# A change to a kernel

A Trainium2 kernel in raw Bass. Each change is traced through the code before it is run; then its result is given, and at the end why.

## The inputs

From the reference program:

~~~python
kernel_name = 'mk_prb_d1_jaxref_r8_12c2d6'
~~~

The reference program's inputs, by name, type and shape:

~~~text
L0_attn_hidden_states: float32 [4, 512, 512]
L0_attn_Wq: float32 [4096, 512]
L0_attn_Wk: float32 [1024, 512]
L0_attn_Wv: float32 [1024, 512]
L0_attn_Wo: float32 [512, 4096]
L0_attn_Wg: float32 [4096, 512]
L0_attn_Win: float32 [32, 512]
L0_attn_dt_bias: float32 [32]
L0_attn_A_log_bias: float32 [32]
L0_attn_gnorm_w: float32 [128]
L0_ffn_router_w: float32 [512, 16]
L0_ffn_router_b: float32 [16]
L0_ffn_router_bias: float32 [16]
L0_ffn_ew1: float32 [16, 512, 128]
L0_ffn_eb1: float32 [16, 128]
L0_ffn_ew2: float32 [16, 512, 128]
L0_ffn_eb2: float32 [16, 128]
L0_ffn_ew3: float32 [16, 128, 512]
L0_ffn_eb3: float32 [16, 512]
L0_ffn_sw1: float32 [512, 256]
L0_ffn_sb1: float32 [256]
L0_ffn_sw2: float32 [512, 256]
L0_ffn_sb2: float32 [256]
L0_ffn_sw3: float32 [256, 512]
L0_ffn_sb3: float32 [512]
~~~

## The kernel

This version passes the check below. Parts that the changes do not touch are left out, as marked.

~~~python
from contextlib import ExitStack
import numpy as np
import concourse.bass as bass
from concourse import mybir
F32 = mybir.dt.float32
F32R = mybir.dt.float32r
I32 = mybir.dt.int32
ALU = mybir.AluOpType
ACT = mybir.ActivationFunctionType
AX = mybir.AxisListType
P = 128
HID = 512
KC = HID // P
H, KV, D = 32, 8, 128
HG = H // KV
B, L = 4, 512
NCH = L // P
HALVES = 2
ROWS = B // HALVES
NT = ROWS * NCH
NTA = HALVES * NT
TOK = NT * P
E, GROUPS = 16, 4
# ... lines 24 to 27 left out
LN_EPS = 1e-5
# ... lines 29 to 35 stand in the diff
XQ = 6
CONSTS = 15
CONST_DMAS = 10
RT = E + E * E + MT
def build(nc, x, order, wq, wg, wkv, wo, wlog, dtb, alog, gnw, rb, rbias, ws1, wm, brow, b1, b2, rtab, cos, sin,
          gdram, xnd, xts, coefd, rld, bdram, slotmap, part, osd, out):
    ctx = ExitStack()
    with ctx:
        place = {}
        def sb(name, shape, dt=F32):
# ... lines 46 to 48 left out
        def as_f32(name):
            offset, shape = place[name]
            return nc.alloc_sbuf_tensor_at(name + "_f32", shape, F32, offset=offset)
        def pb(name):
            return ctx.enter_context(nc.psum_tensor(name, [P, 512], F32))
        gate = sb("gate", [P, HG, 512])
        yb = sb("yb", [P, NCH, 512])
# ... lines 56 to 61 left out
        coef = sb("coef", [P, 4, NT, H])
# ... lines 63 to 74 left out
        wgh = sb("wgh", [P, KC, 512], F32R)
        wgl = sb("wgl", [P, KC, 512], F32R)
        woh = sb("woh", [P, HG, 512], F32R)
        wol = sb("wol", [P, HG, 512], F32R)
        wkvh = sb("wkvh", [P, KC, 256], F32R)
        wkvl = sb("wkvl", [P, KC, 256], F32R)
        stage = sb("stage", [P, 2, 512])
        qh = sb("qh", [P, HG, 512], F32R)
        ql = sb("ql", [P, HG, 512], F32R)
        kh = sb("kh", [P, 512], F32R)
        kl = sb("kl", [P, 512], F32R)
        knh = sb("knh", [P, 3, P], F32R)
        knl = sb("knl", [P, 3, P], F32R)
        vh = sb("vh", [P, 512], F32R)
# ... lines 89 to 91 left out
        t2 = sb("t2", [P, 2, 512])
        y2 = sb("y2", [P, 512])
        rs = sb("rs", [P, NCH, 512])
        zh = sb("zh", [P, 512], F32R)
        zl = sb("zl", [P, 512], F32R)
        gbc = sb("gbc", [P, 2, 512])
        gm = sb("gm", [P, 2, 512])
        wfh = sb("wfh", [P, 512], F32R)
        wfl = sb("wfl", [P, 512], F32R)
        st = sb("st", [P, 512])
        sth = sb("sth", [P, 512], F32R)
        stl = sb("stl", [P, 512], F32R)
        vwh = sb("vwh", [P, 512], F32R)
        vwl = sb("vwl", [P, 512], F32R)
        cosb = sb("cosb", [P, 512])
        sinb = sb("sinb", [P, 512])
        ones = sb("ones", [P, P])
        ident = sb("ident", [P, P])
        upper = sb("upper", [P, P])
# ... lines 111 to 113 left out
        dtbb = sb("dtbb", [P, H])
        nA = sb("nA", [P, H])
        rbb = sb("rbb", [P, E])
# ... lines 117 to 120 left out
        rstd = sb("rstd", [P, NTA])
        lneps = sb("lneps", [P, 1])
        rmseps = sb("rmseps", [P, 1])
        one = sb("one", [P, 1])
        def flat(t):
# ... lines 126 to 140 stand in the diff
        shift = zhf[:, 192:192 + NTA]
# ... lines 142 to 154 stand in the diff
            return gate[:, t - NT, :] if t < NT + 4 else yb[:, t - NT - 4, :]
        def xt_group(g):
            if g < NT // 4:
                ts = slice(g * L, (g + 1) * L)
# ... lines 159 to 192 left out
        HH = [kh[:], vh[:], zh[:], wfh[:]]
        HL = [kl[:], vl[:], zl[:], wfl[:]]
        FW = [(wqfh, wqfl), (wgfh, wgfl)]
# ... lines 196 to 216 left out
        PJ = [pb("PJ0"), pb("PJ1")]
        SC, TR, YI, YE, CS, OU = [pb(n) for n in ("SC", "TR", "YI", "YE", "CS", "OU")]
        LG = [SC, YI]
        TB = [PJ[0], PJ[1], OU, YE]
# ... lines 221 to 224 left out
        DN = [[OU, YE, YI, SC], [YI, SC, YI, SC]]
        MX, MU, MH, MO = [PJ[0], PJ[1]], [TR, CS], SC, [OU, YE]
        def sem(name):
            return ctx.enter_context(nc.semaphore(name))
        per_step = dict(
            proj=10, tr=2, score=4, cstate=3, yinter=3, yintra=4, ssq=4, oproj=4,
            vraw=1, ropehi=5, vhi=1, knhi=1, dec=4, expg=3, vwhi=3, whi=4, sthi=3, tanh=4, ysq=4, ssqc=4,
            rsln=1, rms=1, zhi=4,
            coef=1, roperd=5, rope=5, q3lo=1, knlo=1, wsc=4, wlo=4, vwlo=3, stt=3, stlo=3, yt=3, y=4, gated=4, u=4, z=4, accd=4,
            ropelo=4, vlo=1, gmask=4, zlo=4,
        )
        LAGGED = {"oproj", "rsln", "rms", "zhi", "z", "accd", "zlo"}
        S = {k: sem("s_" + k) for k in per_step}
        const_in = sem("const_in")
# ... lines 239 to 248 left out
        wsplit_lo = sem("wsplit_lo")
        gb_in = [sem("gb_in0"), sem("gb_in1")]
        g_out = sem("g_out")
        dseq = sem("dve_chain")
        aseq = sem("act_chain")
# ... lines 254 to 256 left out
        xt_made = sem("xt_made")
# ... lines 258 to 264 stand in the diff
        lt_copied = sem("lt_copied")
        wl_hi = sem("wl_hi")
        wl_lo = sem("wl_lo")
        logits = sem("logits")
        to_act = sem("to_act")
        to_dve = sem("to_dve")
        g_made = sem("g_made")
        cums = sem("cums")
        gcum_made = sem("gcum_made")
        gtr = sem("gtr")
# ... lines 275 to 281 stand in the diff
        rtb_in = sem("rtb_in")
# ... lines 283 to 299 left out
        u_hi = sem("u_hi")
# ... lines 301 to 307 stand in the diff
        m3_hi = sem("m3_hi")
        m3_lo = sem("m3_lo")
# ... lines 310 to 319 left out
        m_dn = sem("m_dn")
# ... lines 321 to 347 left out
        def hold(eng, semaphore, count):
            eng.wait_ge(semaphore, count)
            eng.sem_inc(passed, 1)
        def wkvflat(t, j):
            return t[:, 2 * j:2 * j + 2, :].rearrange("p a b -> p (a b)")
# ... lines 353 to 356 left out
        def z_lo(pool, at, c, hi=zh, lo=zl):
            at.wait("zhi", c + 1)
            nc.gpsimd.tensor_tensor(lo[:], yb[:, c, :], hi[:].bitcast(F32), ALU.subtract).then_inc(S["zlo"], 1)
# ... lines 360 to 371 stand in the diff
            xv = x.rearrange("h t p n -> p (h t) n")
# ... lines 373 to 385 left out
            for t in range(NTA + 1):
                if t > NT:
                    hold(sp, xt_lo, t)
                    for k in range(2):
                        w = ((qh, ql), (woh, wol))[(t - 1 - NT) // 4][k]
                        sp.dma_start(xts[k, :, t - 1 - NT, :], plain(w[:, (t - 1) % 4, :])).then_inc(
# ... lines 392 to 417 stand in the diff
                    at = At(sp, s, half)
# ... lines 419 to 431 left out
                    def att_piece(j, src):
                        piece(half, (6 + kv * 14 + j, j % 2), src)
                    def row(w, k, j):
                        return w[bass.ds(k, 1), j].rearrange("o p n -> (o p) n")
                    if b == 0:
# ... lines 437 to 454 stand in the diff
                        att_piece(4, row(wo, kv, 0))
                        att_piece(5, row(wo, kv, 1))
# ... lines 457 to 557 left out
        def _(pool):
            g = nc.gpsimd
            made = [0]
            def link(ins):
                made[0] += 1
                ins.then_inc(const_made, 1)
                pool.wait_ge(const_made, made[0])
# ... lines 565 to 592 left out
            def step(half, kv, b, first=False):
# ... lines 594 to 597 left out
                    def gmasked(c):
                        pool.wait_ge(gb_in[c % 2], (s * 2 + c // 2 + 1) * 16)
                        if c < 2:
                            at.before("wlo", c + 3)
                        else:
                            at.wait("wlo", c - 1)
                        g.tensor_tensor(gm[:, c % 2, :].rearrange("p (h i) -> p h i", h=HG),
                                        gbc[:, c % 2, :].rearrange("p (h i) -> p h i", h=HG),
                                        amask[:].unsqueeze(1).broadcast_to([P, HG, P]),
                                        ALU.add).then_inc(S["gmask"], 1)
                    def rope_lo(i, hi, lo):
                        at.wait("ropehi", i + 1)
                        g.tensor_tensor(lo, t2[:, (5 * b + i) % 2, :], hi.bitcast(F32),
                                        ALU.subtract).then_inc(S["ropelo"], 1)
                    def v_lo():
                        at.wait("vhi", 1)
                        g.tensor_tensor(vl[:], vf[:], vh[:].bitcast(F32), ALU.subtract).then_inc(S["vlo"], 1)
                    def weight_lo(i):
                        if b == 0:
                            w_lo(i, wgh[:, i, :], wgl[:, i, :])
                        else:
                            w_lo(4 + i, woh[:, i, :], wol[:, i, :])
# ... lines 620 to 633 stand in the diff
                        weight_lo(1)
                        gmasked(0)
                        rope_lo(0, kh[:], kl[:])
# ... lines 637 to 722 left out
        def _(act):
            a = nc.scalar
            def split_hi(half, n, hi_out):
                act.wait_ge(stg[n[1]], ((piece_base(half) + n[0] - n[1]) // 2 + 1) * 16)
                a.activation(hi_out, stage[:, n[1], 0:hi_out.shape[-1]], ACT.Copy).then_inc(wsplit_hi, 1)
            for dst, src in ((cosb[:], cos), (sinb[:], sin), (dtbb[:], dtb.partition_broadcast(P)),
                             (nA[:], alog.partition_broadcast(P)), (rbb[:], rb.partition_broadcast(P)),
                             (rbiasb[:], rbias.partition_broadcast(P)), (gn[:], gnw), (b1t[:], b1), (b2t[:], b2),
# ... lines 731 to 736 stand in the diff
                    ln_std, 1)
# ... lines 738 to 747 stand in the diff
                a.activation(xt_parts(t)[0], TB[t % 4][:].rearrange("p (k n) -> p k n", k=KC),
                             ACT.Copy).then_inc(xt_hi, 1)
# ... lines 750 to 787 stand in the diff
                at.wait("rsln", 1)
                a.activation(rs[:], rs[:], ACT.Exp, scale=-0.5).then_inc(S["rms"], 1)
# ... lines 790 to 796 left out
            def step(half, kv, b, first=False):
# ... lines 798 to 803 left out
                        def rope_hi(i, hi):
                            at.wait("rope", i + 1)
                            a.activation(hi, t2[:, (5 * b + i) % 2, :], ACT.Copy).then_inc(S["ropehi"], 1)
                        def decay(c):
                            at.wait("gmask", c + 1)
                            for h in range(HG):
                                gv = gm[:, c % 2, h * P:(h + 1) * P]
                                ins = a.activation(gv, gv, ACT.Exp, bias=head(0, c, h))
                            ins.then_inc(S["dec"], 1)
# ... lines 813 to 824 left out
                        def weight_hi(i):
                            if b == 0:
                                w_hi(i, wgh[:, i, :])
                            else:
                                w_hi(4 + i, woh[:, i, :])
# ... lines 830 to 834 left out
                        def v_hi():
                            at.wait("tr", 1)
                            a.activation(vf[:], TR[:], ACT.Copy)
                            a.activation(vh[:], TR[:], ACT.Copy).then_inc(S["vhi"], 1)
                        def kn_hi():
                            at.wait("tr", 2)
# ... lines 841 to 885 stand in the diff
                            if not first:
# ... lines 887 to 899 left out
                        for c in range(NCH):
# ... lines 901 to 904 left out
                            if c < 3:
# ... lines 906 to 913 left out
                                a.activation(sth[:], st[:], ACT.Copy).then_inc(S["sthi"], 1)
                                if b == 1:
# ... lines 916 to 921 stand in the diff
                                if c == 1 and first and half == 0:
                                    act.wait_ge(cf_out, 32)
                                a.activation(rs[:, c - 1, :], TR[:], ACT.Copy).then_inc(S["ssqc"], 1)
# ... lines 925 to 961 left out
            a.activation(sm, sm, ACT.Exp).then_inc(rexp, 1)
            h_hi(0, 1)
# ... lines 964 to 970 stand in the diff
# ... lines 971 to 974 left out
            def w12_hi(k):
# ... lines 976 to 980 left out
# ... lines 981 to 987 stand in the diff
                a.activation(mxh[k % 2], MX[k % 2][:].rearrange("p (k n) -> p k n", k=KC), ACT.Copy).then_inc(mx_hi, 1)
            def evict(i):
                act.wait_ge(m_dn, i + 1 + 4)
# ... lines 991 to 1034 left out
        def _(pe):
            def mm3(out_, a_hi, a_lo, b_hi, b_lo, first, last):
# ... lines 1037 to 1049 stand in the diff
                pe.wait_ge(xt_lo, 4 * g + 4)
# ... lines 1051 to 1056 left out
            def turn_logits(g):
                pe.wait_ge(lt_copied, g + 1)
                for i in range(4):
                    o = (g % 2 * 4 + i) * LW
                    ins = nc.tensor.transpose(LG[g // 2][:, o:o + LW], lturned[g][:, i * P:(i + 1) * P],
                                              ident[0:LW, 0:LW])
                if g % 2:
                    ins.then_inc(logits, 1)
# ... lines 1065 to 1067 left out
            for g in range(4):
                for t in (4 * g + 4, 4 * g + 5):
# ... lines 1070 to 1089 stand in the diff
                    at.wait("zlo", c + 1)
# ... lines 1091 to 1099 left out
            def step(half, kv, b, first=False):
# ... lines 1101 to 1163 left out
                        if first and half == 0:
                            turn_logits(3)
                        at.before("gated", 4)
# ... lines 1167 to 1172 stand in the diff
                        at.before("ssqc", 4)
# ... lines 1174 to 1179 stand in the diff
                        for i in range(3):
                            ins = nc.tensor.transpose(TR[:, i * P:(i + 1) * P], t2[:, (5 * b) % 2, i * P:(i + 1) * P],
                                                      ident[:])
                        ins.then_inc(S["tr"], 1)
# ... lines 1184 to 1195 stand in the diff
                            out_proj(at, 0)
                        if b == 0:
# ... lines 1198 to 1203 stand in the diff
                        for c in range(NCH):
# ... lines 1205 to 1253 left out
            def first_ups(half):
# ... lines 1255 to 1258 left out
                pe.wait_ge(wsplit_lo, shared_base(half) + 4 + 2)
                at.before("ssqc", 4)
                at.before("stt", 3)
# ... lines 1262 to 1276 stand in the diff
            flush(0)
# ... lines 1278 to 1348 left out
        def _(dve):
# ... lines 1350 to 1352 left out
            def link(ins):
                n[0] += 1
                ins.then_inc(dseq, 1)
                dve.wait_ge(dseq, n[0])
            def bc(ap, shape, axis):
                return ap.unsqueeze(axis).broadcast_to(shape)
# ... lines 1359 to 1361 left out
            def aggregate(r):
                ts = LN_GROUPS[r]
# ... lines 1364 to 1369 stand in the diff
                    ln_rstd, 1)
            def low_parts(t):
                dve.wait_ge(xt_hi, t + 1)
# ... lines 1373 to 1384 stand in the diff
                low_parts(t)
# ... lines 1386 to 1443 stand in the diff
                v.scalar_tensor_tensor(yb[:, c, :], yb[:, c, :], gn[:, 0:1], rs[:, c, :], ALU.mult,
                                       ALU.mult).then_inc(S["z"], 1)
# ... lines 1446 to 1449 left out
            def step(half, kv, b, first=False):
# ... lines 1451 to 1491 left out
                        def head_coefs():
                            v.tensor_copy(hcoef[:, b],
                                          coef[:, :, b * NCH:(b + 1) * NCH, bass.ds(kv * HG, HG)]).then_inc(S["coef"], 1)
                            at.wait("coef", 1)
                        def v_rows():
                            at.wait("proj", 2)
                            at.before("ssq", 4)
                            v.tensor_copy(y2[:], PJ[1][:]).then_inc(S["vraw"], 1)
                        def gated(c):
                            at.wait("tanh", c + 1)
# ... lines 1502 to 1526 stand in the diff
                            rope(2, 1)
# ... lines 1528 to 1542 left out
                        for c in range(NCH):
# ... lines 1544 to 1546 left out
                            v.tensor_tensor(wfl[:], gm[:, c % 2, :], wfh[:].bitcast(F32),
                                            ALU.subtract).then_inc(S["wlo"], 1)
                            if c < 3:
                                if half == 1 and c == 0 and b == 1:
# ... lines 1551 to 1558 stand in the diff
                                at.wait("cstate", c + 1)
                                if c == 0:
                                    v.tensor_copy(st[:], CS[:]).then_inc(S["stt"], 1)
# ... lines 1562 to 1684 left out
            def route_ranks():
                link(v.tensor_tensor(prod, m12, over_picks(pos), ALU.mult))
                summed(rr, prod)
# ... lines 1688 to 1823 left out
        wg=by_group(att["Wg"], HG * D),
# ... lines 1825 to 1841 left out
    def scratch(name, shape, dt=F32):
        return nc.dram_tensor(name, shape, dt, kind="Internal").ap()
# ... lines 1844 to 1856 left out
~~~

## The check

Each version is built for the chip and then run in the instruction-level simulator with its race detector on. The run must end, and the outputs must be finite and agree with the reference within bounds. A version can fail by a data race, a semaphore race, a deadlock, NaN or inf, wrong values, a read of memory that it has not written, or a refusal by the build. The simulator fills memory that was never written with NaN and refuses most reads of bytes that still belong to an earlier tile.

## Change 1, to the kernel above

~~~diff
--- before.py
+++ after.py
@@ -29,7 +29,7 @@
 MASKED = -1e30
 LW = H + E
 STEPS = KV * ROWS
-LN_GROUPS = [slice(0, 2), slice(2, 4), slice(4, 8), slice(8, 16)]
+LN_GROUPS = [slice(0, 2), slice(2, 4), slice(4, 6), slice(6, 8), slice(8, 12), slice(12, 16)]
 HALF_PIECES = 6 + 14 * KV + 4
 SECOND_BASE = 120
 PW = 3 * 512 // 4
@@ -126,15 +126,16 @@
             return t[:].rearrange("p a b -> p (a b)")
         def plain(t):
             return t.bitcast(F32)
-        zhf, zlf, qhf, wghf, wglf, wohf, wolf, wfhf, wflf, vwhf, vwlf = [
-            as_f32(name) for name in ("zh", "zl", "qh", "wgh", "wgl", "woh", "wol", "wfh", "wfl", "vwh", "vwl")]
+        zhf, zlf, qhf, wghf, wglf, wohf, wolf, wfhf, wflf, vwhf, vwlf, khf, klf, sthf, stlf = [
+            as_f32(name) for name in ("zh", "zl", "qh", "wgh", "wgl", "woh", "wol", "wfh", "wfl", "vwh", "vwl", "kh",
+                                      "kl", "sth", "stl")]
         gflat, rflat, gmflat = flat(gate), flat(rs), flat(gm)
         wgfh, wgfl, wqfh, wqfl = flat(wgh), flat(wgl), flat(wqh), flat(wql)
-        xring = [t2[:, 0, :], t2[:, 1, :], gbc[:, 0, :], gbc[:, 1, :]]
+        xring = [t2[:, 0, :], t2[:, 1, :], gbc[:, 0, :], gbc[:, 1, :], st[:], y2[:]]
         wlh = wgfh[:, 0:KC * LW].rearrange("p (k n) -> p k n", k=KC)
         wll = wgfl[:, 0:KC * LW].rearrange("p (k n) -> p k n", k=KC)
         wlraw = rflat[:, 0:KC * LW].rearrange("p (k n) -> p k n", k=KC)
-        brraw = gmflat[0:E + 1, 0:768]
+        brraw = nc.alloc_sbuf_tensor_at("brraw", [P, 1024], F32, offset=place["vh"][0])[0:E + 1, 0:768]
         brh, brl = wgfh[0:E + 1, 1024:1792], wgfl[0:E + 1, 1024:1792]
         bst = zhf[:, 0:6 * NTA].rearrange("p (t n) -> p t n", t=NTA)
         mv = zhf[:, 128:128 + 2 * NTA].rearrange("p (t n) -> p t n", t=NTA)
@@ -142,13 +143,19 @@
         lturned = [t[0:LW, :] for t in (wfhf, wflf, vwhf, vwlf)]
         def tokens_heads(t):
             return t.rearrange("p (t n) -> p t n", t=NTA)
-        zz, ee, uu, ll = [tokens_heads(gate[:, j, :]) for j in range(4)]
-        dd, gg = [tokens_heads(yb[:, j, :]) for j in range(2)]
-        gcum = yb[:, 2, :]
+        def tokens_half(t):
+            return t.rearrange("p (t n) -> p t n", t=NT)
+        def two(t):
+            return tokens_half(t[:, 0:NT * H]), tokens_half(t[:, NT * H:2 * NT * H])
+        places = ((sthf[:], stlf[:], khf[:]), (gate[:, 0, :], gate[:, 1, :], yb[:, 0, :]))
+        zz, ee = zip(*[two(p[0]) for p in places])
+        uu, ll = zip(*[two(p[1]) for p in places])
+        dd, gg = zip(*[two(p[2]) for p in places])
+        gcum = (klf[:, 0:NT * H], yb[:, 1, 0:NT * H])
         rlog = zlf[:, 0:NTA * E].rearrange("p (t n) -> p t n", t=NTA)
-        cf = [tokens_heads(rs[:, k, :]) for k in range(4)]
         cfall = rs[:].rearrange("p k (t n) -> p k t n", t=NTA)
-        gT = gmflat[:, 0:512].rearrange("p (a b) -> p a b", a=4)
+        cf = [[tokens_half(rs[:, k, r * NT * H:(r + 1) * NT * H]) for k in range(4)] for r in range(HALVES)]
+        gT = [w.rearrange("p (a b) -> p a b", a=2) for w in (gmflat[:, 0:256], yb[:, 2, 0:256])]
         def xtile(t):
             if t < NT:
                 return acc[:, t, :]
@@ -258,7 +265,9 @@
         xt_tr = sem("xt_tr")
         xt_hi = sem("xt_hi")
         xt_lo = sem("xt_lo")
-        xn_out = [sem(f"xn_out{j}") for j in range(4)]
+        m3_in, m3_from = [sem("m3_in0"), sem("m3_in1")], 32
+        xn_out = [sem(f"xn_out{j}") for j in range(4)] + m3_in
+        xn_all = [16 * 3] * 4 + [16 * 2] * 2
         mb_in, mb_from = [sem(f"mb_in{j}") for j in range(4)], 32
         xts_out = [sem(f"xts_out{j}") for j in range(4)] + mb_in
         lt_made = sem("lt_made")
@@ -275,7 +284,7 @@
         gt_copied = sem("gt_copied")
         rl_made = sem("rl_made")
         cf_made = sem("cf_made")
-        cf_copied = sem("cf_copied")
+        wq_free = sem("wq_free")
         cf_out = sem("cf_out")
         b3_in = sem("b3_in")
         rt_in = sem("rt_in")
@@ -301,7 +310,6 @@
         u_lo = sem("u_lo")
         u_down = sem("u_down")
         u_add = sem("u_add")
-        m3_in = [sem("m3_in0"), sem("m3_in1")]
         mx_in = [sem(f"mx_in{j}") for j in range(4)]
         m12_hi = sem("m12_hi")
         m12_lo = sem("m12_lo")
@@ -360,12 +368,6 @@
         block = ctx.enter_context(nc.Block())
         @block.sync
         def _(sp):
-            for name, n in per_step.items():
-                sp.sem_inc(S[name], n)
-            sp.sem_inc(wsplit_lo, 2)
-            sp.sem_inc(m12_lo, 2)
-            sp.sem_inc(m3_lo, 2)
-            sp.sem_inc(m_dn, 4)
             def piece(half, n, src):
                 hold(sp, wsplit_lo, piece_base(half) + n[0] + 1)
                 sp.dma_start(stage[:, n[1], 0:src.shape[-1]], src).then_inc(stg[n[1]], 16)
@@ -392,26 +394,22 @@
                             xts_out[t - 1 - NT], 16)
                 if t < NTA:
                     hold(sp, xt_made, t + 1)
-                    sp.dma_start(xnd[t], xring[t % 4]).then_inc(xn_out[t % 4], 16)
-                if t in (4, 6, 8, 10):
-                    n = t // 2
+                    sp.dma_start(xnd[t], xring[t % 6]).then_inc(xn_out[t % 6], 16)
+                if t in (6, 7, 11, 12):
+                    n = {6: 2, 7: 3, 11: 4, 12: 5}[t]
                     piece(0, (n, n % 2), wq[0, n - 2])
             hold(sp, br_lo, 1)
             sp.dma_start(bdram[:, 0, :], plain(brh)).then_inc(br_out, 16)
             sp.dma_start(bdram[:, 1, :], plain(brl)).then_inc(br_out, 16)
-            def store_decays():
-                hold(sp, gt_copied, 1)
-                for a in range(HALVES):
-                    for j in range(4):
-                        sp.dma_start(gdram[a, :, j:NT:4, :], gT[j * H:(j + 1) * H, 2 * a:2 * a + 2, :]).then_inc(
-                            g_out, 16)
+            def store_decays(r):
+                hold(sp, gt_copied, r + 1)
+                for j in range(4):
+                    sp.dma_start(gdram[r, :, j:NT:4, :], gT[r][j * H:(j + 1) * H, :, :]).then_inc(g_out, 16)
+            def store_coefs():
                 hold(sp, rl_made, 1)
                 sp.dma_start(rld, rlog.rearrange("p t n -> p (t n)")).then_inc(cf_out, 16)
                 hold(sp, cf_made, 1)
                 sp.dma_start(coefd, cfall[:, :, NT:NTA, :]).then_inc(cf_out, 16)
-                hold(sp, g_out, 16 * NT)
-                for j in range(4):
-                    hold(sp, xn_out[j], 16 * 4)
             def step(half, kv, b, first=False):
                     kvn = (kv + 1) % KV
                     s = half * STEPS + kv * ROWS + b
@@ -437,18 +435,21 @@
                         att_piece(0, row(wg, kv, 0))
                         att_piece(1, row(wg, kv, 1))
                         if first and half == 0:
-                            att_piece(2, row(wg, kv, 2))
-                            att_piece(3, row(wg, kv, 3))
-                            store_decays()
+                            store_decays(0)
+                            hold(sp, g_out, 16 * 4)
+                            for done, count in zip(xn_out, xn_all):
+                                hold(sp, done, count)
                         gload(0)
                         gload(1)
                         if first and half == 1:
                             hold(sp, u_add, 8)
                             sp.dma_start(part.rearrange("t p n -> p t n"), acc[:]).then_inc(part_out, 16)
-                        if not (first and half == 0):
-                            att_piece(2, row(wg, kv, 2))
-                            att_piece(3, row(wg, kv, 3))
+                        att_piece(2, row(wg, kv, 2))
+                        att_piece(3, row(wg, kv, 3))
                         gload(2)
+                        if first and half == 0:
+                            store_coefs()
+                            store_decays(1)
                         if first and half == 1:
                             hold(sp, part_out, 16)
                             sp.dma_start(acc[:], xv[:, NT:NTA, :]).then_inc(x1_in, 16)
@@ -620,14 +621,14 @@
                     if first and half == 0:
                         rope_lo(0, kh[:], kl[:])
                         v_lo()
+                        rope_lo(1, qh[:, 0, :], ql[:, 0, :])
                         weight_lo(0)
                         weight_lo(1)
-                        rope_lo(1, qh[:, 0, :], ql[:, 0, :])
+                        rope_lo(2, qh[:, 1, :], ql[:, 1, :])
+                        gmasked(0)
+                        rope_lo(3, qh[:, 2, :], ql[:, 2, :])
                         weight_lo(2)
                         weight_lo(3)
-                        rope_lo(2, qh[:, 1, :], ql[:, 1, :])
-                        rope_lo(3, qh[:, 2, :], ql[:, 2, :])
-                        gmasked(0)
                         gmasked(1)
                     else:
                         weight_lo(0)
@@ -731,6 +732,7 @@
                              (orderb[:], order.partition_broadcast(P))):
                 act.dma_start(dst, src).then_inc(const_in, 16)
             act.wait_ge(const_made, CONSTS)
+            a.activation(klf[:, 511:512], one[:, 0:1], ACT.Sqrt)
             def deviation(r):
                 act.wait_ge(ln_stats, r + 1)
                 a.activation(rstd[:, LN_GROUPS[r]], mv[:, LN_GROUPS[r], 1], ACT.Sqrt, bias=lneps[:, 0:1]).then_inc(
@@ -738,10 +740,10 @@
             def normalise(t):
                 r = [i for i, ts in enumerate(LN_GROUPS) if ts.start <= t < ts.stop][0]
                 act.wait_ge(ln_rstd, r + 1)
-                if t >= 4:
-                    act.wait_ge(xn_out[t % 4], 16 * (t // 4))
-                    act.wait_ge(xt_tr, t - 3)
-                a.activation(xring[t % 4], xtile(t), ACT.Identity, scale=rstd[:, t:t + 1],
+                if t >= 6:
+                    act.wait_ge(xn_out[t % 6], 16 * (t // 6))
+                    act.wait_ge(xt_tr, t - 5)
+                a.activation(xring[t % 6], xtile(t), ACT.Identity, scale=rstd[:, t:t + 1],
                              bias=shift[:, t:t + 1]).then_inc(xt_made, 1)
             def high_parts(t):
                 act.wait_ge(xt_tr, t + 1)
@@ -750,38 +752,52 @@
             def copy_turned(g):
                 act.wait_ge(lt_made, g + 1)
                 a.activation(lturned[g], LTB[g % 2][0:LW, :], ACT.Copy).then_inc(lt_copied, 1)
+            def decays_exp(r):
+                act.wait_ge(to_act, 3 * r + 1)
+                a.activation(ee[r], ee[r], ACT.Exp, scale=-1.0).then_inc(to_dve, 1)
+            def decays_log(r):
+                act.wait_ge(to_act, 3 * r + 2)
+                a.activation(ll[r], uu[r], ACT.Ln).then_inc(to_dve, 1)
+            def decays_ends(r):
+                act.wait_ge(to_act, 3 * r + 3)
+                for k in (2, 3):
+                    a.activation(cf[r][k], cf[r][k], ACT.Exp).then_inc(to_dve, 1)
+            def decays_turned(r):
+                act.wait_ge(gtr, r + 1)
+                a.activation(gT[r], LG[r][:, 0:256].rearrange("p (a b) -> p a b", a=2), ACT.Copy).then_inc(
+                    gt_copied, 1)
             deviation(0)
             act.wait_ge(wl_in, 16)
             a.activation(wlh, wlraw, ACT.Copy).then_inc(wl_hi, 1)
             a.activation(onesr[:], ones[:], ACT.Copy)
             normalise(0)
             normalise(1)
-            deviation(1)
             for t in range(NTA):
-                if t == 2:
-                    deviation(2)
-                elif t == 6:
-                    deviation(3)
+                if t in (0, 1, 2, 4, 6):
+                    deviation((1, 2, 3, 3, 4, 4, 5)[t])
                 if t + 2 < NTA:
                     normalise(t + 2)
                 high_parts(t)
-                if t in (1, 2):
-                    split_hi(0, (t - 1, t - 1), wkvflat(wkvh, t - 1))
-                elif t in (4, 6, 8, 10):
-                    n = t // 2
+                if t in (3, 4):
+                    split_hi(0, (t - 3, t - 3), wkvflat(wkvh, t - 3))
+                elif t in (9, 10, 14, 15):
+                    n = {9: 2, 10: 3, 14: 4, 15: 5}[t]
                     split_hi(0, (n, n % 2), wqh[:, n - 2, :])
-                if t in (7, 11, 15):
+                if t in (5, 9, 13):
                     copy_turned(t // 4 - 1)
-                if t == 12:
+                if t == 6:
                     act.wait_ge(br_in, 16)
                     a.activation(brh, brraw, ACT.Copy).then_inc(br_hi, 1)
-                elif t == 5:
+                elif t == 7:
                     act.wait_ge(const_in, 16 * CONST_DMAS)
                     a.activation(gn[:], gn[:], ACT.Copy, scale=0.5).then_inc(aseq, 1)
                     a.activation(b1t[:], b1t[:], ACT.Copy, scale=0.5).then_inc(aseq, 1)
-            a.activation(nA[:], nA[:], ACT.Exp).then_inc(aseq, 1)
+                elif t == 12:
+                    decays_exp(0)
+                    a.activation(nA[:], nA[:], ACT.Exp).then_inc(aseq, 1)
             act.wait_ge(aseq, 3)
             copy_turned(3)
+            decays_log(0)
             def rms_batch(at, half):
                 at.before("ssqc", 4)
                 a.activation(rs[:], rs[:], ACT.Ln, scale=1.0 / D, bias=rmseps[:, 0:1]).then_inc(S["rsln"], 1)
@@ -841,45 +857,46 @@
                             a.activation(knh[:], TR[:, 0:3 * P].rearrange("p (a b) -> p a b", a=3),
                                          ACT.Copy).then_inc(S["knhi"], 1)
                         if first and half == 0:
-                            act.wait_ge(to_act, 1)
-                            a.activation(ee, ee, ACT.Exp, scale=-1.0).then_inc(to_dve, 1)
+                            act.wait_ge(cums, 1)
                             rope_hi(0, kh[:])
-                            act.wait_ge(to_act, 2)
-                            a.activation(ll, uu, ACT.Ln).then_inc(to_dve, 1)
+                            decays_ends(0)
                             v_hi()
+                            decays_turned(0)
+                            for done in xts_out:
+                                act.wait_ge(done, 32)
+                            rope_hi(1, qh[:, 0, :])
+                            decays_exp(1)
                             act.wait_ge(br_out, 48)
                             weight_hi(0)
                             weight_hi(1)
-                            for done in xts_out:
-                                act.wait_ge(done, 32)
-                            rope_hi(1, qh[:, 0, :])
-                            weight_hi(2)
                             kn_hi()
-                            weight_hi(3)
                             rope_hi(2, qh[:, 1, :])
-                            act.wait_ge(to_act, 3)
-                            a.activation(cf[2], cf[2], ACT.Exp).then_inc(to_dve, 1)
-                            a.activation(cf[3], cf[3], ACT.Exp).then_inc(to_dve, 1)
+                            decays_log(1)
                             rope_hi(3, qh[:, 2, :])
-                            act.wait_ge(gtr, 1)
-                            a.activation(gT, YE[:].rearrange("p (a b) -> p a b", a=4), ACT.Copy).then_inc(
-                                gt_copied, 1)
-                            rope_hi(4, qh[:, 3, :])
                             at.wait("coef", 1)
                             vw_hi(0)
+                            decay(0)
+                            weight_hi(2)
+                            weight_hi(3)
+                            rope_hi(4, qh[:, 3, :])
+                            decays_ends(1)
+                            decays_turned(1)
                             silu_gate(0)
-                            decay(0)
                         else:
                             if b == 0:
                                 at.before("proj", 10)
                             else:
                                 at.before("oproj", 4)
                             if half == 1 and b == 1 and type(kv) is int:
+                                rms_batch(at, half)
                                 act.wait_ge(slots_made, 1)
-                            weight_hi(0)
-                            weight_hi(1)
-                            if not first:
-                                rms_batch(at, half)
+                                weight_hi(0)
+                                weight_hi(1)
+                            else:
+                                weight_hi(0)
+                                weight_hi(1)
+                                if not first:
+                                    rms_batch(at, half)
                             rope_hi(0, kh[:])
                             v_hi()
                             rope_hi(1, qh[:, 0, :])
@@ -916,6 +933,8 @@
                                     for j in (2 * c, 2 * c + 1):
                                         w_hi(8 + j, wkvflat(wkvh, j) if j < 2 else wqh[:, j - 2, :])
                                 silu_gate(c + 1)
+                                if c == 1 and first and half == 0:
+                                    act.wait_ge(g_out, 16 * 8)
                                 exp_g(c + 1)
                             if c:
                                 at.wait("ssq", c)
@@ -964,7 +983,7 @@
             for f in (2, 3):
                 h_act(0, f)
                 h_hi(0, f)
-            act.wait_ge(u_down, NT)
+            act.wait_ge(wq_free, 1)
             for j in range(4):
                 split_hi(1, (2 + j, j % 2), wqh[:, j, :])
             attention(1)
@@ -981,7 +1000,7 @@
                 act.wait_ge(m12_lo, k + 1)
                 a.activation(w12h[k % 2], raw, ACT.Copy).then_inc(m12_hi, 1)
             def w3_hi(k):
-                act.wait_ge(m3_in[k % 2], 16 * (k // 2 + 1))
+                act.wait_ge(m3_in[k % 2], m3_from + 16 * (k // 2 + 1))
                 a.activation(w3h[k % 2], raw3[k % 2], ACT.Copy).then_inc(m3_hi, 1)
             def x_hi(k):
                 act.wait_ge(mx_tr, k + 1)
@@ -1037,13 +1056,19 @@
                 nc.tensor.matmul(out_, a_hi, b_hi, start=first, stop=False)
                 nc.tensor.matmul(out_, a_hi, b_lo, start=False, stop=False)
                 return nc.tensor.matmul(out_, a_lo, b_hi, start=False, stop=last)
+            for name, n in per_step.items():
+                pe.sem_inc(S[name], n)
+            pe.sem_inc(wsplit_lo, 2)
+            pe.sem_inc(m12_lo, 2)
+            pe.sem_inc(m3_lo, 2)
+            pe.sem_inc(m_dn, 4)
             pe.wait_ge(const_made, CONSTS)
             def turn_rows(t):
                 pe.wait_ge(xt_made, t + 1)
                 if t >= 4:
                     pe.wait_ge(xt_lo, t - 3)
                 for k in range(KC):
-                    ins = nc.tensor.transpose(TB[t % 4][:, k * P:(k + 1) * P], xring[t % 4][:, k * P:(k + 1) * P],
+                    ins = nc.tensor.transpose(TB[t % 4][:, k * P:(k + 1) * P], xring[t % 6][:, k * P:(k + 1) * P],
                                               ident[:])
                 ins.then_inc(xt_tr, 1)
             def turned_logits(g):
@@ -1070,20 +1095,20 @@
                     if t < NTA:
                         turn_rows(t)
                 turned_logits(g)
-                if g:
-                    turn_logits(g - 1)
                 for t in (4 * g + 6, 4 * g + 7):
                     if t < NTA:
                         turn_rows(t)
-            def sum_decays():
-                pe.wait_ge(g_made, 1)
-                nc.tensor.matmul(OU[:], upper[:], gg.rearrange("p t n -> p (t n)"), start=True, stop=True)
-                nc.tensor.matmul(CS[:], ones[:], gg.rearrange("p t n -> p (t n)"), start=True, stop=True).then_inc(
-                    cums, 1)
-            def turn_decays():
-                pe.wait_ge(gcum_made, 1)
-                for i in range(4):
-                    ins = nc.tensor.transpose(YE[:, i * P:(i + 1) * P], gcum[:, i * P:(i + 1) * P], ident[:])
+                if g < 3:
+                    turn_logits(g)
+            def sum_decays(r):
+                pe.wait_ge(g_made, r + 1)
+                values = gg[r].rearrange("p t n -> p (t n)")
+                nc.tensor.matmul(LG[r][:, 0:256], upper[:], values, start=True, stop=True)
+                nc.tensor.matmul(LG[r][:, 256:512], ones[:], values, start=True, stop=True).then_inc(cums, 1)
+            def turn_decays(r):
+                pe.wait_ge(gcum_made, r + 1)
+                for i in range(2):
+                    ins = nc.tensor.transpose(LG[r][:, i * P:(i + 1) * P], gcum[r][:, i * P:(i + 1) * P], ident[:])
                 ins.then_inc(gtr, 1)
             def out_proj(at, c, heads=range(HG), hi=zh, lo=zl, bank=OU):
                 if heads[0] == 0:
@@ -1167,6 +1192,8 @@
                         project(1, [wkvh[:, k, P:2 * P] for k in range(KC)], [wkvl[:, k, P:2 * P] for k in range(KC)])
                         if b == 0:
                             weights(0)
+                        if first and half == 0:
+                            sum_decays(0)
                         at.wait("roperd", 1)
                         proj_q(0)
                         at.wait("vraw", 1)
@@ -1174,6 +1201,8 @@
                         for i in range(4):
                             ins = nc.tensor.transpose(TR[:, i * P:(i + 1) * P], y2[:, i * P:(i + 1) * P], ident[:])
                         ins.then_inc(S["tr"], 1)
+                        if first and half == 0:
+                            turn_decays(0)
                         proj_q(1)
                         at.wait("rope", 1)
                         at.wait("vhi", 1)
@@ -1184,12 +1213,10 @@
                         for j in (2, 3):
                             at.wait("roperd", j)
                             proj_q(j)
-                            if j == 2 and first and half == 0:
-                                sum_decays()
                         if b == 1:
                             weights(8)
                         if first and half == 0:
-                            turn_decays()
+                            sum_decays(1)
                         if half == 1 and type(kv) is int:
                             pe.wait_ge(u_add, NT)
                         if not first:
@@ -1198,6 +1225,8 @@
                             weights(4)
                         at.wait("roperd", 4)
                         proj_g(0)
+                        if first and half == 0:
+                            turn_decays(1)
                         at.wait("ropelo", 4)
                         at.wait("q3lo", 1)
                         scores(0)
@@ -1262,15 +1291,21 @@
                 shared_up(half, 1)
             def shared_down(half, blk, tiles=range(NCH)):
                 pe.wait_ge(u_lo, u_count(half, 2 * blk + 1))
+                def product(t, j):
+                    ts = slice(t * P, (t + 1) * P)
+                    return mm3(DN[half][t][:], HH[2 * blk + j][:, ts], HL[2 * blk + j][:, ts],
+                               FW[j][0][:, 1024:1536], FW[j][1][:, 1024:1536], j == 0, False)
+                if half == 0 and blk == 1:
+                    for t in range(NCH):
+                        pe.wait_ge(u_add, t + 1)
+                        ins = product(t, 0)
+                    ins.then_inc(wq_free, 1)
                 for t in tiles:
-                    if half == 0 and blk:
-                        pe.wait_ge(u_add, t + 1)
-                    elif half == 1 and blk * NCH + t >= 2:
+                    if half == 1 and blk * NCH + t >= 2:
                         pe.wait_ge(u_add, NT + blk * NCH + t - 1)
-                    ts = slice(t * P, (t + 1) * P)
-                    for j in range(2):
-                        mm3(DN[half][t][:], HH[2 * blk + j][:, ts], HL[2 * blk + j][:, ts], FW[j][0][:, 1024:1536],
-                            FW[j][1][:, 1024:1536], j == 0, False)
+                    if half or blk == 0:
+                        product(t, 0)
+                    product(t, 1)
                     nc.tensor.matmul(DN[half][t][:], onesr[0:2, :], b3s, start=False, stop=True).then_inc(u_down, 1)
             attention(0)
             first_ups(0)
@@ -1364,6 +1399,8 @@
                 for t in range(ts.start, ts.stop):
                     ins = v.bn_aggr(mv[:, t, :], bst[:, t, :])
                 ins.then_inc(ln_stats, 1)
+            def scales(r):
+                ts = LN_GROUPS[r]
                 dve.wait_ge(ln_std, r + 1)
                 link(v.reciprocal(rstd[:, ts], rstd[:, ts]))
                 v.scalar_tensor_tensor(shift[:, ts], mv[:, ts, 0], -1.0, rstd[:, ts], ALU.mult, ALU.mult).then_inc(
@@ -1373,12 +1410,56 @@
                 hi, lo = xt_parts(t)
                 v.tensor_tensor(lo, TB[t % 4][:].rearrange("p (k n) -> p k n", k=KC), plain(hi),
                                 ALU.subtract).then_inc(xt_lo, 1)
+            shape = [P, NT, H]
+            def decays_a(r):
+                dve.wait_ge(logits, r + 1)
+                lg = LG[r][:, 0:NT * LW].rearrange("p (t n) -> p t n", t=NT)
+                link(v.tensor_tensor(zz[r], lg[:, :, 0:H], bc(dtbb[:], shape, 1), ALU.add))
+                link(v.tensor_scalar(dd[r], zz[r], -1.0, None, ALU.mult))
+                v.tensor_tensor(ee[r], zz[r], dd[r], ALU.max).then_inc(to_act, 1)
+                ins = v.tensor_tensor(rlog[:, r * NT:(r + 1) * NT, :], lg[:, :, H:LW], bc(rbb[:], [P, NT, E], 1),
+                                      ALU.add)
+                if r:
+                    ins.then_inc(rl_made, 1)
+            def decays_b(r):
+                dve.wait_ge(to_dve, 4 * r + 1)
+                link(v.tensor_scalar(uu[r], ee[r], 1.0, None, ALU.add))
+                v.tensor_scalar(dd[r], uu[r], 1.0, None, ALU.subtract).then_inc(to_act, 1)
+            def decays_c(r):
+                dve.wait_ge(to_act, 3 * r + 2)
+                link(v.tensor_scalar(gg[r], dd[r], 0.0, None, ALU.is_equal))
+                link(v.tensor_tensor(dd[r], dd[r], gg[r], ALU.add))
+                link(v.reciprocal(dd[r], dd[r]))
+                link(v.tensor_tensor(dd[r], dd[r], ee[r], ALU.mult))
+                dve.wait_ge(to_dve, 4 * r + 2)
+                link(v.tensor_tensor(ll[r], ll[r], gg[r], ALU.add))
+                link(v.tensor_tensor(ll[r], ll[r], dd[r], ALU.mult))
+                link(v.scalar_tensor_tensor(cf[r][1], zz[r], 0.0, ll[r], ALU.max, ALU.add))
+                link(v.tensor_scalar(gg[r], cf[r][1], -1.0, None, ALU.mult))
+                v.tensor_tensor(gg[r], gg[r], bc(nA[:], shape, 1), ALU.mult).then_inc(g_made, 1)
+            def decays_d(r):
+                dve.wait_ge(cums, r + 1)
+                link(v.tensor_copy(gcum[r], LG[r][:, 0:256]))
+                gc3 = tokens_half(gcum[r])
+                last3 = tokens_half(LG[r][:, 256:512])
+                v.tensor_scalar(cf[r][0], gc3, -1.0, None, ALU.mult).then_inc(gcum_made, 1)
+                v.tensor_tensor(cf[r][2], last3, gc3, ALU.subtract)
+                v.tensor_copy(cf[r][3], last3).then_inc(to_act, 1)
+            def decays_e(r):
+                dve.wait_ge(to_dve, 4 * r + 4)
+                link(v.tensor_tensor(cf[r][2], cf[r][2], cf[r][1], ALU.mult))
+                if r:
+                    dve.sem_inc(cf_made, 1)
+                else:
+                    link(v.tensor_copy(coef[:], cfall[:, :, 0:NT, :]))
             stats(0)
             link(stats(1))
             aggregate(0)
+            scales(0)
             stats(2)
             link(stats(3))
             aggregate(1)
+            scales(1)
             dve.wait_ge(wl_hi, 1)
             v.tensor_tensor(wll, wlraw, plain(wlh), ALU.subtract).then_inc(wl_lo, 1)
             for t in range(NTA):
@@ -1386,58 +1467,21 @@
                 if t < 6:
                     stats(2 * t + 4)
                     ins = stats(2 * t + 5)
-                    if t in (1, 5):
+                    if t in (0, 1, 3, 5):
                         link(ins)
-                        aggregate(t // 4 + 2)
-                elif t == 13:
+                        aggregate((2, 3, 4, 4, 5, 5)[t])
+                if t in (1, 2, 4, 6):
+                    scales((1, 2, 3, 3, 4, 4, 5)[t])
+                if t == 8:
                     dve.wait_ge(br_hi, 1)
                     v.tensor_tensor(brl, brraw, plain(brh), ALU.subtract).then_inc(br_lo, 1)
-            dve.wait_ge(const_in, 16 * CONST_DMAS)
-            shape = [P, NT, H]
-            def decays_a():
-                for r in range(HALVES):
-                    dve.wait_ge(logits, r + 1)
-                    lg = LG[r][:, 0:NT * LW].rearrange("p (t n) -> p t n", t=NT)
-                    ins = v.tensor_tensor(zz[:, r * NT:(r + 1) * NT, :], lg[:, :, 0:H], bc(dtbb[:], shape, 1), ALU.add)
-                link(ins)
-                link(v.tensor_scalar(dd, zz, -1.0, None, ALU.mult))
-                v.tensor_tensor(ee, zz, dd, ALU.max).then_inc(to_act, 1)
-            def router_logits():
-                for r in range(HALVES):
-                    lg = LG[r][:, 0:NT * LW].rearrange("p (t n) -> p t n", t=NT)
-                    ins = v.tensor_tensor(rlog[:, r * NT:(r + 1) * NT, :], lg[:, :, H:LW], bc(rbb[:], [P, NT, E], 1),
-                                          ALU.add)
-                ins.then_inc(rl_made, 1)
-            def decays_b():
-                dve.wait_ge(to_dve, 1)
-                link(v.tensor_scalar(uu, ee, 1.0, None, ALU.add))
-                v.tensor_scalar(dd, uu, 1.0, None, ALU.subtract).then_inc(to_act, 1)
-            def decays_c():
-                dve.wait_ge(to_act, 2)
-                link(v.tensor_scalar(gg, dd, 0.0, None, ALU.is_equal))
-                link(v.tensor_tensor(dd, dd, gg, ALU.add))
-                dve.wait_ge(to_dve, 2)
-                v.tensor_tensor(ll, ll, gg, ALU.add)
-                link(v.reciprocal(dd, dd))
-                link(v.tensor_tensor(ll, ll, ee, ALU.mult))
-                link(v.tensor_tensor(ll, ll, dd, ALU.mult))
-                link(v.scalar_tensor_tensor(cf[1], zz, 0.0, ll, ALU.max, ALU.add))
-                link(v.tensor_scalar(gg, cf[1], -1.0, None, ALU.mult))
-                v.tensor_tensor(gg, gg, bc(nA[:], [P, NTA, H], 1), ALU.mult).then_inc(g_made, 1)
-            def decays_d():
-                dve.wait_ge(cums, 1)
-                link(v.tensor_copy(gcum, OU[:]))
-                gc3 = tokens_heads(gcum)
-                last3 = tokens_heads(CS[:])
-                v.tensor_scalar(cf[0], gc3, -1.0, None, ALU.mult).then_inc(gcum_made, 1)
-                v.tensor_tensor(cf[2], last3, gc3, ALU.subtract)
-                v.tensor_copy(cf[3], last3).then_inc(to_act, 1)
-            def decays_e():
-                dve.wait_ge(to_dve, 4)
-                link(v.tensor_tensor(cf[2], cf[2], cf[1], ALU.mult))
-                dve.sem_inc(cf_made, 1)
-                v.tensor_copy(coef[:], cfall[:, :, 0:NT, :]).then_inc(cf_copied, 1)
-                dve.wait_ge(cf_copied, 1)
+                elif t == 10:
+                    dve.wait_ge(const_in, 16 * CONST_DMAS)
+                    decays_a(0)
+                elif t == 13:
+                    decays_b(0)
+            dve.wait_ge(aseq, 3)
+            decays_c(0)
             def late_z(at, c):
                 at.wait("rms", 1)
                 at.before("u", c + 1)
@@ -1502,25 +1546,27 @@
                             v.scalar_tensor_tensor(gate[:, c, :], gate[:, c, :], 1.0, PJ[c % 2][:], ALU.add,
                                                    ALU.mult).then_inc(S["gated"], 1)
                         if first and half == 0:
-                            dve.wait_ge(xn_out[0], 64)
-                            dve.wait_ge(xn_out[1], 64)
+                            for done, count in zip(xn_out, xn_all):
+                                dve.wait_ge(done, count)
                             rope(0, 0)
-                            decays_a()
+                            decays_d(0)
                             v_rows()
-                            decays_b()
                             rope(1, 0)
-                            decays_c()
+                            decays_e(0)
+                            head_coefs()
+                            decays_a(1)
                             rope(2, 1)
-                            decays_d()
+                            decays_b(1)
                             rope(3, 0)
-                            decays_e()
-                            head_coefs()
+                            decays_c(1)
                             rope(4, 1)
-                            router_logits()
+                            decays_d(1)
                         else:
                             head_coefs()
                             rope(0, 0)
                             v_rows()
+                            if first:
+                                route_ranks()
                             rope(1, 0)
                             if not first:
                                 late_z(at, 0)
@@ -1551,8 +1597,10 @@
                                     dve.wait_ge(x1_in, 16)
                                 if not first:
                                     late_acc(at, c, 1 - b)
-                                elif half == 1:
-                                    (route_ranks, route_bases, route_gates)[c]()
+                                elif half == 0 and c == 0:
+                                    decays_e(1)
+                                elif half == 1 and c < 2:
+                                    (route_bases, route_gates)[c]()
                                 if c < 2:
                                     vw_lo(c + 1)
                             if c < 3:
~~~

### Trace

1. Hunks in order.
- `LN_GROUPS`: six groups instead of four.
- Aliases: `khf, klf, sthf, stlf` added. `xring` gets `st` and `y2` as slots 4 and 5. `brraw` moves from `gm` to the address of `vh`. Decay arrays split per half: r=0 in `sth`, `stl`, `kh`, with `gcum[0]` in `kl`; r=1 in `gate`, `yb`. `gT` is split.
- Semaphores: `m3_in` doubles as `xn_out[4:6]`, `wq_free` is new, `cf_copied` is gone.
- SP: initial increments removed; stores modulo 6; pieces at t 6, 7, 11, 12; `store_decays(r)`, `store_coefs`.
- Pool: reordered first step.
- ACT: `klf[:, 511:512]` warm-up, modulo 6 waits, decay functions per half, first-step order, `rms_batch` moved, `g_out` wait, `wq_free`, `m3_from`.
- PE: initial increments added; per-half `sum_decays`/`turn_decays` on `LG[r]` (SC, YI); `shared_down` reordered.
- DVE: `scales` split off; decays per half inside the t loop and the first step; `route_ranks` earlier.

2. Initial increments. Could an SP wait on `wsplit_lo` be met by other increments now that PE posts the 2? Piece 0 needs 1 and piece 1 needs 2; a split low part needs its piece, so it follows PE's increment. Piece 2 needs 3, which is the initial 2 plus one real split. `pe.sem_inc` stands ahead of `pe.wait_ge(const_made, CONSTS)` and of every transpose, so the attention waits follow it through `xt_tr`. No fault found.

3. Ring of six. Slots 0..3 carry t = 0,6,12 through 3,9,15, three stores each: 48. Slots 4 and 5 carry 4,10 and 5,11: 32. These are `xn_all = [16 * 3] * 4 + [16 * 2] * 2`. For t=10, `16 * (t // 6)` = 16 on slot 4, and `xt_tr` >= 5 covers PE's read of row 4. For t=15 the wait is 32 on slot 3, with `xt_tr` >= 10. `m3_from = 32` matches. DVE waits for all six before `rope(0, 0)` and `v_rows`, so `y2` and `t2` are free.

4. Groups. ACT t=0 calls `deviation(1)`; t=1 `deviation(2)`, needing `aggregate(2)` from DVE t=0; t=2 `deviation(3)`, from DVE t=1. `normalise(4)` at ACT t=2 needs `ln_rstd` 3, from `scales(2)` at DVE t=1, which needs `deviation(2)` and `high_parts(1)`, both at ACT t=1. `normalise(8)` at t=6 needs `scales(4)` at DVE t=4. `normalise(12)` at t=10 needs `scales(5)` at DVE t=6. No cycle.

5. Logits. PE at g=1 turns rows 8, 9, then logits 1, rows 10, 11, then `turn_logits(1)`, which raises `logits` to 1. ACT gives `copy_turned(1)` at t=9 and `normalise(11)` at t=9. DVE `decays_a(0)` after `low_parts(10)` therefore gets its value. `decays_b(0)` at DVE t=13 needs ACT's `decays_exp(0)` at t=12, which needs `to_act` 1 from DVE t=10. These waits progress.

6. Bank reuse. `sum_decays(0)` writes both halves of `LG[0]` after `g_made` 1, which follows DVE's last read in `decays_a(0)`. The second `start=True` clears only bits of the bank, not data, as the Trainium skill's PSUM page says, and neither group accumulates further. `turn_decays(0)` overwrites columns 0..255 after `gcum_made`, while DVE's next operations read columns 256..511 of the same bank (`last3`). Is that a collision? In `decays_d`, the `gcum_made` increment rides on `v.tensor_scalar(cf[r][0], ...)`, and then `v.tensor_tensor(cf[r][2], last3, gc3, ALU.subtract)` and `v.tensor_copy(cf[r][3], last3)` read the bank. PE waits only for `gcum_made`, plus `vraw` in program order. For r=0, `v_rows` comes after `decays_d(0)` on DVE and PE waits `vraw` before `turn_decays(0)`, so those reads precede it in the strict FIFO. For r=1 PE waits `roperd` 4 and issues `proj_g(0)` first. The `roperd` count comes from DVE ropes: `rope(4, 1)` precedes `decays_d(1)`, so it does not cover the two reads. PE writing YI beside DVE reading YI has no printed ordering besides `gcum_made`; the body of `proj_g` is left out, so this one remains possible and unsettled.

7. `kh` as `dd[0], gg[0]`. ACT's `rope_hi(0, kh[:])` overwrites it. `act.wait_ge(cums, 1)` stands in front; `cums` 1 follows PE's read of `gg[0]`, and DVE's uses of `dd[0]` precede `g_made`. That closes `kh`.

8. `kl` as `gcum[0] = klf[:, 0:NT * H]`, columns 0..255. Its writer is DVE in `decays_d(0)`: `dve.wait_ge(cums, 1)` then `v.tensor_copy(gcum[r], LG[r][:, 0:256])`. DVE reads it twice more as `gc3`, and PE reads it in `turn_decays(0)`. The other writer is Pool's `rope_lo(0, kh[:], kl[:])`, all 512 columns. What orders it after those? Pool runs `at.wait("ropehi", i + 1)` and then the subtract. `ropehi` 1 comes from ACT's `rope_hi(0, kh[:])`, which waits `cums` >= 1 and `rope` 1. DVE posts `rope` 1 in `rope(0, 0)`, before `decays_d(0)`.

9. The chain by hand. PE posts `cums` = 1. DVE finishes `rope(0, 0)`. From here ACT may run `rope_hi(0)` and DVE may run the `gcum` copy, side by side. When ACT completes, Pool writes `kl`. DVE's copy, its `gc3` reads and PE's transposes are all after `rope` 1 on other queues; nothing in Pool's path waits for `gcum_made` or `gtr`. PE additionally puts `proj_q(0)`, the `vraw` wait and four TR transposes ahead of `turn_decays(0)`, so Pool's single subtract has ample time to land first. The transposes would then read rope low parts as cumulative decays, or DVE's copy would spoil `kl`.

10. Could an unseen line close it? The Pool step's lines 594 to 597 are left out, but the branch itself prints `rope_lo(0, kh[:], kl[:])` directly under `if first and half == 0:`. Before the change `gcum` lived in `yb[:, 2, :]`, so no wait for it was needed there. ACT waits `gtr` only in `decays_turned(0)`, after `rope_hi(0)`, `decays_ends(0)` and `v_hi()`, hence too late to guard `kl`.

11. Remaining places. `brraw` over `vh` and following bytes is read by ACT at t=6 and DVE at t=8, before `v_hi`. `gate` and `yb` for r=1 are used once the x tiles there are normalised; `silu_gate(0)` follows `decays_turned(1)`. `gT[1]` in `yb[:, 2]` is guarded by `act.wait_ge(g_out, 16 * 8)` before `exp_g(2)`. `shared_down` keeps six products plus bias per bank, with `j == 0` starting each bank.

12. Weighing. The overlap on `kl` in the first step has no ordering edge in the printed code, and both accesses occur on every run. It precedes the possible YI overlap of step 6. Wrong values could follow, but the race detector is expected to report the unordered `kl`/`klf` accesses first.

Verdict before the run: it fails with a data race (chance of passing: 8 in 100).

### Result

The version failed with a data race.

~~~text
RaceCondition: Single-core race (core 0)
WRITE(kl) without proper synchronization with prior op READ(kl_f32_62) which is DVE instruction #84, but this WRITE is only synchronized with DVE instructions through #81.
Prior Instruction I-10204 : DVE TensorTensor out=[dt.float32@rs_set+1024:[[2048, 128], [1, 256]]] in=[dt.float32@SC_set+256:[[512, 128], [1, 256]], dt.float32@kl_f32_62_set:[[512, 128], [1, 256]]] op=AluOpType.subtract 
Current Instruction I-1338 :  PL TensorTensor wait:S[s_ropehi]>=6 out=[dt.float32r@kl_set:[[512, 128], [1, 512]]] in=[dt.float32@t2_set:[[1024, 128], [1, 512]], dt.float32@kh_set:[[512, 128], [1, 512]]] op=AluOpType.subtract  update:S[s_ropelo]++1
~~~

## Trying a fix

Steps 8 to 10 found this fault. The current write, `kl` on PL after `s_ropehi`>=6, is `rope_lo(0, kh[:], kl[:])`; the prior read of `kl_f32_62`, DVE #84, is the `cf[0][2]` subtract. Pool is ordered only through DVE #81. Step 6's YI overlap is mended too.

~~~diff
--- before.py
+++ after.py
@@ -620,4 +620,5 @@
                             w_lo(4 + i, woh[:, i, :], wol[:, i, :])
                     if first and half == 0:
+                        pool.wait_ge(gtr, 1)
                         rope_lo(0, kh[:], kl[:])
                         v_lo()
@@ -1108,4 +1109,5 @@
             def turn_decays(r):
                 pe.wait_ge(gcum_made, r + 1)
+                pe.wait_ge(to_act, 3 * r + 3)
                 for i in range(2):
                     ins = nc.tensor.transpose(LG[r][:, i * P:(i + 1) * P], gcum[r][:, i * P:(i + 1) * P], ident[:])
~~~

`gtr` 1 follows PE's transposes of `gcum[0]`. The added `to_act` wait, 3 then 6, puts those transposes behind both `last3` reads and the `gc3` reads, so Pool's write follows every use of `kl`. PE reaches `turn_decays(0)` through printed waits that need no `ropelo`, so a deadlock looks unlikely. The main risk is another reuse hidden behind this race, in YI, `gate`, `yb` or the new ring slots, where left-out lines decide. Chance of passing: 70 in 100.

The patched version passed the check.

The run confirms that the two waits together leave no reported race or deadlock; the patched version was not run on a chip. It cures the `kl` fault. The YI wait is not proven alone, and makes PE's `gcum_made` wait redundant. `rope_lo(0, ...)`, and Pool work behind it, no longer overlap the first half's turned decays. "through printed waits that need no `ropelo`" leans on left-out lines: the body of `weights(0)` is not printed.

## Why change 1 failed

The rule, from the message and code: an overwrite must be ordered, directly or through other waits, after every earlier read or write of the bytes on another engine. Before the change `gcum` lay in `yb[:, 2, :]`, which `rope_lo(0, kh[:], kl[:])` does not write, so `ropehi` alone was enough for that line. On a chip the engines are unsynchronized, per the Trainium skill's overview, so decays could be corrupted; not run.

The trace in hindsight. The forecast before the first run was right. Steps 8 to 10 decided it. Step 9's "has ample time to land first" is a timing guess. Step 6 was right to leave the YI bank open: `turn_decays(1)` follows `sum_decays(1)` and `proj_g(0)`, but in the printed code of change 1 it waits only for `gcum_made`, posted ahead of DVE's two reads of `last3` in that bank; the patched version adds a wait for `to_act` 6, posted by the second of them. No message names that pair. Steps 2 and 11 rested partly on left-out lines.

To carry over. When a scratch array moves onto another buffer's bytes, list every read and write of the scratch on each engine and check that the buffer's next write is ordered, directly or through other waits, after the last of them on each engine.
